# A change to a kernel

A Trainium2 kernel in raw Bass. Each change is traced through the code before it is run; then its result is given, and at the end why.

## The inputs

From the reference program:

~~~python
kernel_name = 'mk_seq_postln_d2_jaxref_r8_9cd775'
~~~

The reference program's inputs, by name, type and shape:

~~~text
L0_attn_x: float32 [1, 2048, 128]
L0_attn_Q_w: float32 [16, 128, 64]
L0_attn_Q_b: float32 [16, 64]
L0_attn_K_w: float32 [16, 128, 64]
L0_attn_K_b: float32 [16, 64]
L0_attn_V_w: float32 [16, 128, 64]
L0_attn_V_b: float32 [16, 64]
L0_attn_O_w: float32 [16, 64, 128]
L0_attn_O_b: float32 [128]
L0_ffn_w1_w: float32 [512, 128]
L0_ffn_w1_s: float32 [512]
L0_ffn_w2_w: float32 [512, 128]
L0_ffn_w2_s: float32 [512]
L0_ffn_h1_w: float32 [512, 512]
L0_ffn_h1_s: float32 [512]
L0_ffn_h2_w: float32 [512, 512]
L0_ffn_h2_s: float32 [512]
L0_ffn_w3_w: float32 [128, 512]
L0_ffn_w3_s: float32 [128]
L1_attn_wq: float32 [128, 128]
L1_attn_bq: float32 [128]
L1_attn_wk: float32 [128, 128]
L1_attn_bk: float32 [128]
L1_attn_wv: float32 [128, 128]
L1_attn_bv: float32 [128]
L1_attn_wo: float32 [128, 128]
L1_attn_bo: float32 [128]
L1_attn_wfq: float32 [128, 128]
L1_attn_bfq: float32 [128]
L1_attn_wfg: float32 [128, 128]
L1_attn_bfg: float32 [128]
L1_attn_up: float32 [16, 1, 8]
L1_attn_uz: float32 [16, 1, 8]
L1_ffn_W: float32 [128, 128]
L1_ffn_b: float32 [128]
L1_ffn_lora_down: float32 [4, 100]
L1_ffn_lora_up: float32 [50, 4]
L1_ffn_down_aux: float32 [100, 128]
L1_ffn_up_aux: float32 [128, 50]
~~~

## The kernel

This version passes the check below. Parts that the changes do not touch are left out, as marked.

~~~python
import math
from contextlib import ExitStack
import numpy as np
import concourse.bass as bass
from concourse import mybir
F32 = mybir.dt.float32
F16 = mybir.dt.float16
BF16 = mybir.dt.bfloat16
ALU = mybir.AluOpType
ACT = mybir.ActivationFunctionType
AX = mybir.AxisListType
P = 128
S = 2048
DM = 128
NT = S // P
QC = 512
NQ = S // QC
H0, D0 = 16, 64
H1, D1 = 16, 8
HID = 512
# ... lines 21 to 25 left out
def norm_block(nc, tag, yt, x_sb, xt, ident, out_dram=None, tokens_first=False):
    with ExitStack() as ctx:
        def sb(name, shape, dt):
            return ctx.enter_context(nc.sbuf_tensor(f"{name}_{tag}", shape, dt))
        def sem(name):
            return ctx.enter_context(nc.semaphore(f"{name}_{tag}"))
# ... lines 32 to 63 left out
        def _(act):
# ... lines 65 to 67 left out
            if out_dram is None:
                for g in range(4):
                    act.wait_ge(s_xp, g + 1)
                    act.activation(xt[:, g * QC:(g + 1) * QC], ps_t[:, g, :], ACT.Copy).then_inc(s_xc, 1)
                act.wait_ge(s_xc, 4)
        @block.vector
        def _(dve):
            done = [0]
            def link(ins):
                done[0] += 1
                ins.then_inc(s_dv, 1)
                dve.wait_ge(s_dv, done[0])
# ... lines 80 to 90 left out
            def apply(g):
# ... lines 92 to 99 left out
                for t in range(4):
                    n = 4 * g + t
                    dve.tensor_scalar(x_sb[:, n, :], y_tile(n), mv[:, n, 0:1], rstd[:, n:n + 1],
                                      ALU.subtract, ALU.mult).then_inc(s_n, 1)
# ... lines 104 to 108 left out
        if out_dram is not None:
            @block.sync
            def _(sp):
                for g in range(4):
                    sp.wait_ge(s_n, 4 * g + 4)
                    sp.dma_start(out_dram.rearrange("(t p) d -> p t d", p=P)[:, 4 * g:4 * g + 4, :],
                                 x_sb[:, 4 * g:4 * g + 4, :]).then_inc(s_out, 16)
                sp.wait_ge(s_out, 64)
def build(nc, a, out):
# ... lines 118 to 120 left out
    x_sb = persist.enter_context(nc.sbuf_tensor("x_sb", [P, NT, DM], F32))
    xt = persist.enter_context(nc.sbuf_tensor("xt", [P, S], F32))
    yt = persist.enter_context(nc.sbuf_tensor("yt", [P, S], F32))
    ident = persist.enter_context(nc.sbuf_tensor("ident", [P, P], F32))
    NH = HID // P
    LAYERS = (("w1", NH, 1), ("w2", NH, 1), ("h1", NH, NH), ("h2", NH, NH), ("w3", 1, NH))
    mid = ExitStack()
    wt = {n: mid.enter_context(nc.sbuf_tensor(f"wt_{n}", [P, i, o * P], F32)) for n, o, i in LAYERS}
    sc = {n: mid.enter_context(nc.sbuf_tensor(f"sc_{n}", [P, o], F32)) for n, o, i in LAYERS}
    with ExitStack() as ctx:
        def sb(name, shape, dt=F32):
            return ctx.enter_context(nc.sbuf_tensor(name, shape, dt))
        def psum(name, shape, dt=F32):
            return ctx.enter_context(nc.psum_tensor(name, shape, dt))
        def sem(name):
            return ctx.enter_context(nc.semaphore(name))
        NPAIR = H0 // 2
# ... lines 138 to 149 left out
        hi = {n: sb(f"{n}_hi", [P, 2, S], F16) for n in "qk"}
        lo = {n: sb(f"{n}_lo", [P, 2, S], F16) for n in "qk"}
# ... lines 152 to 263 left out
        def _(sp):
# ... lines 265 to 279 left out
            for u in range(NU):
# ... lines 281 to 283 left out
                for h in range(2):
                    for r in range(2):
                        row = 64 * h + 32 * r
# ... lines 287 to 323 left out
        def _(act):
            for n, dst in (("k", wk), ("q", wq), ("v", wv)):
                act.dma_start(dst[:, :, :], a[f"L0_attn_{n.upper()}_w"].rearrange("h m d -> m h d")).then_inc(s_ldw[n], 16)
            for g in (1, 3):
                act.wait_ge(s_xt, g + 1)
                act.activation(xt[:, g * QC:(g + 1) * QC], ps_e[:, g // 2, g % 2], ACT.Copy).then_inc(s_xtc, 1)
# ... lines 330 to 349 left out
            def copy_pv(u):
# ... lines 351 to 353 left out
                act.activation(pv_raw[:, u % 2], ps_o[:, :], ACT.Copy).then_inc(s_oc, 1)
# ... lines 355 to 385 left out
        def _(pe):
# ... lines 387 to 392 left out
            def values(out, p, g):
                for t in range(4):
                    mm = pe.matmul(out[:, t * P:(t + 1) * P], xt[:, (4 * g + t) * P:(4 * g + t + 1) * P],
                                   wv[:, 2 * p:2 * p + 2, :].rearrange("m h d -> m (h d)"), start=True, stop=True)
                return mm
            def max_products(b):
                u, t, c = BLOCKS[b]
                p, qc = divmod(u, NQ)
# ... lines 401 to 403 left out
                if p > 0 and b == BEND[u - 1] and qc == 0:
                    pe.wait_ge(s_yf, AT["qk", 8 * p + 7] + 1)
                for h in range(2):
                    rows = slice(D0 * h, D0 * h + D0)
                    mm = pe.matmul(ps_x[:, h, 0:w], hi["q"][rows, p % 2, (4 * qc + t) * P:(4 * qc + t + 1) * P],
                                   hi["k"][rows, p % 2, c * QC:c * QC + w], start=True, stop=c < qc)
                if c < qc:
                    mm.then_inc(s_xp, 1)
            def max_mask(b):
                u, t, c = BLOCKS[b]
                w = width(b)
                if c == u % NQ:
                    for h in range(2):
                        mm = pe.matmul(ps_x[:, h, w - P:w], identb[:, :], mask[:, :], start=False, stop=True)
                    mm.then_inc(s_xp, 1)
# ... lines 419 to 421 left out
            def use_y(op):
# ... lines 423 to 428 left out
                elif kind == "qk":
                    last = proj(ps_y[:, :], *divmod(i, 8))
                elif kind == "v":
                    last = values(ps_y, *divmod(i, 4))
# ... lines 433 to 451 left out
            def scores(turn, xs):
                u, kt = TURNS[turn]
                p, qc = divmod(u, NQ)
                o = off(qc, kt)
                keys = slice(kt * P, (kt + 1) * P)
                queries = slice(qc * QC + o, (qc + 1) * QC)
                out = ps_e[:, turn % 2]
                j = diag(qc, kt)
# ... lines 460 to 464 left out
                for n, (k_part, q_part) in enumerate(products):
                    for h in range(2):
                        rows = slice(D0 * h, D0 * h + D0)
                        mm = pe.matmul(out[:, h, o:], k_part["k"][rows, p % 2, keys], q_part["q"][rows, p % 2, queries],
                                       start=n == 0 and turn % 2 == 0, stop=n == 2 and j is None and turn % 2 == 1)
                if j is None and turn % 2 == 1:
                    mm.then_inc(s_st, 1)
                for b in xs:
                    max_products(b)
                if j is not None:
                    for h in range(2):
                        for b in range(o // P, j):
                            pe.matmul(out[:, h, b * P:(b + 1) * P], allneg[:, :], identb[:, :], start=False, stop=False)
                        mm = pe.matmul(out[:, h, j * P:(j + 1) * P], mask[:, :], identb[:, :], start=False,
                                       stop=turn % 2 == 1)
                    if turn % 2 == 1:
                        mm.then_inc(s_st, 1)
# ... lines 482 to 489 left out
            def maxima(turn, first):
                u, kt = TURNS[turn]
                o = off(u % NQ, kt)
                for h in range(2):
                    row = 64 * h + 32 * first
                    mm = pe.matmul(ps_e[:, turn % 2, h, o:], negone[row:row + 2, :], mrow[row:row + 2, u % 4, o:],
                                   start=first == 1, stop=first == 0)
                return mm
            def pv(turn):
                u, kt = TURNS[turn]
                p, qc = divmod(u, NQ)
                o = off(qc, kt)
                pe.wait_ge(s_ex, turn + 1)
                if kt == 0:
                    if u > 0:
                        pe.wait_ge(s_oc, u)
                    if p > 0 and qc == 0:
                        pe.wait_ge(s_yf, AT["v", 4 * p + 3] + 1)
                for h in range(2):
                    mm = pe.matmul(ps_o[D0 * h:D0 * h + D0, o:], v[:, p % 2, kt, D0 * h:D0 * h + D0],
                                   probs[:, turn % RING, h, o:], start=kt == 0, stop=kt == 4 * qc + 3,
                                   skip_group_check=True)
                mm.then_inc(s_pv, 1)
            pe.wait_ge(s_cst, 4)
            for g in range(4):
                pe.wait_ge(s_ldx[g], 16)
                for t in range(4):
                    tr = pe.transpose(ps_e[:, g // 2, g % 2, t * P:(t + 1) * P], x_sb[:, 4 * g + t, :], ident[:, :])
# ... lines 518 to 528 left out
            for p in range(NPAIR):
                mm = pe.matmul(ps_o[:, 0:1], wo[:, p, :], bv[:, p:p + 1], start=p == 0, stop=p == NPAIR - 1)
            mm.then_inc(s_ob, 1)
# ... lines 532 to 551 left out
        def _(dve):
# ... lines 553 to 559 left out
            for i in range(8):
                n, c = "kq"[i % 2], i // 2
                cols = slice(c * QC, (c + 1) * QC)
                dve.wait_ge(s_pjh, i + 1)
                dve.scalar_tensor_tensor(lo[n][:, 0, cols], ps_e[:, i % 4 // 2, i % 2], (bk if n == "k" else bq)[:, 0:1],
                                         hi[n][:, 0, cols], ALU.add, ALU.subtract).then_inc(s_pjl, 1)
# ... lines 566 to 571 left out
            def split_max(u):
# ... lines 573 to 579 left out
                dve.tensor_tensor(maxhl[:, :, 1, :], rowmax[:, :, :], maxhl[:, :, 0, :], ALU.subtract).then_inc(s_mhl, 1)
            def empty(op):
# ... lines 582 to 587 left out
                elif kind == "qk":
                    (p, i), c = divmod(i, 8), i % 8 // 2
                    name = "kq"[i % 2]
                    cols = slice(c * QC, (c + 1) * QC)
                    dve.wait_ge(s_hi, 8 * (p - 1) + i + 1)
                    dve.scalar_tensor_tensor(lo[name][:, p % 2, cols], ps_y[:, :], (bk if name == "k" else bq)[:, p:p + 1],
                                             hi[name][:, p % 2, cols], ALU.add, ALU.subtract).then_inc(s_yf, 1)
# ... lines 595 to 601 left out
                elif kind == "yo":
                    cols = slice(i % NQ * QC, (i % NQ + 1) * QC)
# ... lines 604 to 608 left out
                    dve.tensor_tensor(yt[:, cols], yt[:, cols], ps_y[:, :], ALU.add).then_inc(s_yf, 1)
# ... lines 610 to 614 left out
            dve.tensor_tensor(obias[:, :], ps_o[:, 0:1], bo[:, :], ALU.add).then_inc(s_ob, 1)
            dve.wait_ge(s_ob, 2)
            dve.wait_ge(s_xtc, 4)
            dve.tensor_scalar(yt[:, :], xt[:, :], obias[:, 0:1], None, ALU.add).then_inc(s_yi, 1)
# ... lines 619 to 626 left out
    NC = 4
    KB = S // NC
    HG = 4
    NG = H1 // HG
    HALF = S // 2
    Q_PART, K_PART = (0, 0, 0, 1, 1, 2), (0, 1, 2, 0, 1, 0)
    R_A = len(Q_PART) * D1
    R_W1, R_W0, R_M, R_END = R_A + 6, R_A + 9, R_A + 12, R_A + 14
    GR = R_M - R_A
    assert R_END <= 64
    NJ = 8
    JB = S // NJ
    qd = nc.dram_tensor("q_rows", (H1, R_A, S), BF16, kind="Internal").ap()
    kd = nc.dram_tensor("k_rows", (H1, R_A, S), BF16, kind="Internal").ap()
    gd = nc.dram_tensor("g_rows", (GR, NC, H1, S), BF16, kind="Internal").ap()
# ... lines 642 to 647 stand in the diff
        def psum(name, shape, dt=F32):
            return ctx.enter_context(nc.psum_tensor(name, shape, dt))
        def sem(name):
# ... lines 651 to 657 stand in the diff
        veps = sb("veps", [P, 4])
        root = sb("root", [P, 4])
        rstd = sb("rstd", [P, 4])
        t1 = sb("t1", [P, 4])
        xn = sb("xn", [P, 4, P])
        w1 = {n: sb(f"l1_{n}", [P, DM]) for n in ("wq", "wk", "wv", "wfq", "wfg")}
        col = {n: sb(f"l1_{n}", [P, 1]) for n in ("bq", "bk", "bfq", "bfg", "up", "uz")}
        bv = sb("l1_bv", [P, DM])
        mq = sb("mq", [P, 2, QC])
# ... lines 667 to 674 stand in the diff
        glop = sb("glop", [P, NQ])
# ... lines 676 to 681 stand in the diff
        uu = sb("uu", [P, NC, JB])
        f1 = sb("f1", [P, NC, JB])
        f0 = sb("f0", [P, NC, JB])
        gparts = {n: sb(f"parts_{n}", [P, 3, m, JB], BF16) for n, m in (("a", 1), ("w1", NC), ("w0", NC))}
        dj = sb("dj", [1, KB])
# ... lines 687 to 690 left out
        ps_h = [psum(f"ps_h{n}", [P, QC]) for n in range(2)]
        ps_t = psum("ps_t", [P, QC])
        ps_j = psum("ps_j", [P, QC])
        s_w = sem("s_w")
        s_i = sem("s_i")
# ... lines 696 to 701 stand in the diff
        s_rt = sem("s_rt")
        s_g = sem("s_g")
        s_ga = sem("s_ga")
        s_u = sem("s_u")
        s_gu = sem("s_gu")
# ... lines 707 to 709 left out
        s_jf = sem("s_jf")
        s_qs = sem("s_qs")
        s_pd = sem("s_pd")
        s_pq = sem("s_pq")
        s_pk = sem("s_pk")
# ... lines 715 to 717 left out
        s_ca = sem("s_ca")
        s_pp = sem("s_pp")
        s_sg = sem("s_sg")
        s_na = sem("s_na")
        s_f = sem("s_f")
# ... lines 723 to 728 stand in the diff
        T_USES += [("n1", NQ - 1)]
        T_AT = {use: 2 * n for n, use in enumerate(T_USES)}
        J_AT = {(kind, c): 4 * c + n for c in range(NQ) for n, kind in enumerate("qkvf")}
        J_AT.update({(kind, NQ - 1): 4 * (NQ - 1) + n for n, kind in enumerate("qfkv")})
        J_FREE = dict(J_AT)
        J_FREE.update({("k", NQ - 1): J_AT["q", NQ - 1] + 1, ("v", NQ - 1): J_AT["q", NQ - 1] + 2})
        U_W = {(c, o): 5 * c + o for c in range(NQ) for o in range(NH + 1)}
        CHUNK = [slice(c * QC, (c + 1) * QC) for c in range(NQ)]
        def j_bank(kind, c):
            return ps_j if c < NQ - 1 else {"q": ps_h[0], "f": ps_h[1], "k": ps_u[0], "v": ps_u[1]}[kind]
        block = ctx.enter_context(nc.Block())
        @block.sync
        def _(sp):
            for n in ("wq", "wk", "wv", "wfq", "wfg"):
                sp.dma_start(w1[n][:, :], a[f"L1_attn_{n}"]).then_inc(s_w, 16)
            with nc.allow_non_contiguous_dma(reason="small columns"):
                for n in ("bq", "bk", "bfq", "bfg"):
                    sp.dma_start(col[n][:, :], a[f"L1_attn_{n}"].rearrange("(m a) -> m a", a=1)).then_inc(s_w, 16)
                for n in ("up", "uz"):
                    sp.dma_start(col[n][:, :], a[f"L1_attn_{n}"].rearrange("h a d -> (h d) a")).then_inc(s_w, 16)
# ... lines 749 to 751 left out
            n_d = 0
            for j in range(2):
                for r in range(R_END - R_A):
                    src = r % 2 if r < 6 else 2 if r < 9 else 3 if r < 12 else 4
                    row = 64 * j + R_A + r
                    sp.dma_start(krows[row:row + 1].rearrange("a b h (c n) -> a (b h c) n", n=KB),
                                 crow[0:1, src:src + 1, :].to_broadcast([1, 2 * HG * HALF // KB, KB]))\
                        .then_inc(s_dr, 16)
                    n_d += 1
            for c in range(NQ):
# ... lines 762 to 769 stand in the diff
                        sp.wait_ge(s_hi[n], i + 1)
                    else:
# ... lines 772 to 780 stand in the diff
            pool.iota(dj[:, :], pattern=[[1, KB]], base=-(KB // 2), channel_multiplier=0,
                      allow_small_or_imprecise_dtypes=True).then_inc(s_i, 1)
            pool.wait_ge(s_i, 2)
            pool.affine_select(out=blk[:, :], in_=blk[:, :], compare_op=ALU.is_ge, fill=0.0,
                               base=0, pattern=[[-D1, H1]], channel_multiplier=1).then_inc(s_i, 1)
            pool.wait_ge(s_i, 3)
            pool.affine_select(out=blk[:, :], in_=blk[:, :], compare_op=ALU.is_ge, fill=0.0,
# ... lines 788 to 800 stand in the diff
            def to_tokens(norm, c):
                n = T_AT[norm, c]
                if n:
                    pe.wait_ge(s_tf, n)
                if norm == "n1":
                    pe.wait_ge(s_gu, U_W[c, NH] + 1)
# ... lines 807 to 814 left out
            def gate_up(c, o):
                n = NH * c + o
# ... lines 817 to 820 left out
                pe.matmul(ps_g[n % 2][:, :], wt["w1"][:, 0, o * P:(o + 1) * P], xt[:, CHUNK[c]], start=True, stop=True)\
# ... lines 822 to 825 left out
                pe.matmul(ps_u[m % 2][:, :], wt["w2"][:, 0, o * P:(o + 1) * P], xt[:, CHUNK[c]], start=True, stop=True)\
                    .then_inc(s_u, 1)
            def hidden(c, k, o):
                n = 2 * NH * c + NH * k + o
                if n >= 2:
                    pe.wait_ge(s_ha, n - 1)
                for i in range(NH):
                    if o == 0:
                        if k == 0:
                            pe.wait_ge(s_gu, U_W[c, i] + 1)
                        else:
                            pe.wait_ge(s_ha, 2 * NH * c + i + 1)
                    mm = pe.matmul(ps_h[n % 2][:, :], wt[("h1", "h2")[k]][:, i, o * P:(o + 1) * P],
                                   (act_a, act_b)[k][:, i, :], start=i == 0, stop=i == NH - 1)
                mm.then_inc(s_h, 1)
            def last_layer(c):
                m = U_W[c, NH]
                pe.wait_ge(s_gu, m - 1)
                for i in range(NH):
                    pe.wait_ge(s_ha, 2 * NH * c + NH + i + 1)
                    mm = pe.matmul(ps_u[m % 2][:, :], wt["w3"][:, i, :], act_c[:, i, :], start=i == 0, stop=i == NH - 1)
                mm.then_inc(s_u, 1)
            def project(kind, c):
                n = J_AT[kind, c]
                if c < NQ - 1:
                    if n:
                        pe.wait_ge(s_jf, n)
                elif kind == "f":
                    pe.wait_ge(s_jf, J_AT["q", c] + 1)
                if kind == "q":
                    if c == 0:
                        pe.wait_ge(s_w, 192)
                    pe.wait_ge(s_tf, T_AT["n1", c] + 2)
                out = j_bank(kind, c)
                if kind == "v":
                    for t in range(4):
                        mm = pe.matmul(out[:, t * P:(t + 1) * P], xt[:, (4 * c + t) * P:(4 * c + t + 1) * P],
                                       w1["wv"][:, :], start=True, stop=True)
                elif kind == "f":
                    mm = pe.matmul(out[:, :], w1["wfq"][:, :], mq[:, c % 2], start=True, stop=True)
                else:
                    mm = pe.matmul(out[:, :], w1["wq" if kind == "q" else "wk"][:, :], xt[:, CHUNK[c]], start=True, stop=True)
                mm.then_inc(s_jp, 1)
            to_tokens("n0", 0)
            to_features("n0", 0)
            for c in range(NQ):
                for o in range(NH):
# ... lines 873 to 875 left out
                for o in range(NH - 1):
# ... lines 877 to 879 left out
                hidden(c, 0, NH - 1)
# ... lines 881 to 883 left out
                if c > 0:
                    project("q", c - 1)
                hidden(c, 1, 1)
                if c > 0:
                    project("k", c - 1)
# ... lines 889 to 891 left out
                if c > 0:
                    project("v", c - 1)
                hidden(c, 1, 3)
                if c > 0:
                    project("f", c - 1)
                last_layer(c)
# ... lines 898 to 918 stand in the diff
                act.wait_ge(s_ve, n + 1)
                act.activation(root[:, :], veps[:, :], ACT.Sqrt).then_inc(s_rt, 1)
            def features_out(norm, c):
                act.wait_ge(s_tp, T_AT[norm, c] + 2)
                act.activation(xt[:, CHUNK[c]], ps_t[:, :], ACT.Copy).then_inc(s_tf, 1)
            def silu(c, o):
                n = NH * c + o
                act.wait_ge(s_g, n + 1)
                if n >= 2:
                    act.wait_ge(s_gu, U_W[divmod(n - 2, NH)] + 1)
                act.activation(gate[:, n % 2, :], ps_g[n % 2][:, :], ACT.Silu, scale=sc["w1"][:, o:o + 1]).then_inc(s_ga, 1)
            def gelu(c, k, o):
                n = 2 * NH * c + NH * k + o
                act.wait_ge(s_h, n + 1)
                if o == 0 and c > 0:
                    if k == 0:
                        act.wait_ge(s_h, 2 * NH * c)
                    else:
                        act.wait_ge(s_u, U_W[c - 1, NH] + 1)
                act.activation((act_b, act_c)[k][:, o, :], ps_h[n % 2][:, :], ACT.Gelu,
                               scale=sc[("h1", "h2")[k]][:, o:o + 1]).then_inc(s_ha, 1)
            def projected(kind, c):
                act.wait_ge(s_jp, J_AT[kind, c] + 1)
                if kind == "q":
                    if c >= 2:
                        act.wait_ge(s_qs, c - 1)
                    act.activation(mq[:, c % 2], j_bank(kind, c)[:, :], ACT.Identity, bias=col["bq"][:, 0:1]).then_inc(s_jf, 1)
                elif kind == "k":
                    if c >= 2:
# ... lines 948 to 954 stand in the diff
                for o in range(NH):
                    silu(c, o)
                if c > 0:
                    square_root(T_AT["n1", c - 1] // 2)
                for o in range(NH - 1):
# ... lines 960 to 962 left out
                gelu(c, 0, NH - 1)
# ... lines 964 to 966 left out
                if c > 0:
                    projected("q", c - 1)
                gelu(c, 1, 1)
                if c > 0:
                    projected("k", c - 1)
                gelu(c, 1, 2)
                if c + 1 < NQ:
                    features_out("n0", c + 1)
                gelu(c, 1, 3)
                if c > 0:
                    projected("f", c - 1)
            c = NQ - 1
# ... lines 979 to 994 stand in the diff
                act.activation(gparts[n][:, 0], src[:, :, :], ACT.Copy).then_inc(s_hi[n], 1)
            for n, src in (("a", na), ("w1", f1), ("w0", f0)):
                act.wait_ge(s_re[n], 1)
                act.activation(gparts[n][:, 1], src[:, :, :], ACT.Copy).then_inc(s_hi[n], 1)
        @block.vector
        def _(dve):
            done = [0]
            def link(ins):
                done[0] += 1
                ins.then_inc(s_dv, 1)
                dve.wait_ge(s_dv, done[0])
            def norm(name, c):
# ... lines 1007 to 1010 left out
                link(ins)
                for t in range(4):
                    ins = dve.bn_aggr(mv[:, t, :], stats[:, t, :])
                link(ins)
                dve.tensor_scalar(veps[:, :], mv[:, :, 1], EPS, None, ALU.add).then_inc(s_ve, 1)
                dve.wait_ge(s_rt, n // 2 + 1)
                dve.wait_ge(s_ve, n // 2 + 1)
                link(dve.reciprocal(rstd[:, :], root[:, :]))
                link(dve.tensor_tensor(t1[:, :], rstd[:, :], rstd[:, :], ALU.mult))
                link(dve.tensor_tensor(t1[:, :], t1[:, :], veps[:, :], ALU.mult))
                link(dve.tensor_scalar(t1[:, :], t1[:, :], -0.5, 1.5, ALU.mult, ALU.add))
                link(dve.tensor_tensor(rstd[:, :], rstd[:, :], t1[:, :], ALU.mult))
                for t in range(4):
                    ins = dve.tensor_scalar(xn[:, t, :], ps_t[:, t * P:(t + 1) * P], mv[:, t, 0:1], rstd[:, t:t + 1],
                                            ALU.subtract, ALU.mult)
                ins.then_inc(s_tf, 1)
            def gated(c, o):
                n, m = NH * c + o, U_W[c, o]
                dve.wait_ge(s_u, m + 1)
                dve.wait_ge(s_ga, n + 1)
                if c > 0 and o == 0:
                    dve.wait_ge(s_h, 2 * NH * (c - 1) + NH)
                dve.scalar_tensor_tensor(act_a[:, o, :], ps_u[m % 2][:, :], sc["w2"][:, o:o + 1], gate[:, n % 2, :],
                                         ALU.mult, ALU.mult).then_inc(s_gu, 1)
            def residual(c):
                m = U_W[c, NH]
                dve.wait_ge(s_u, m + 1)
                dve.scalar_tensor_tensor(yt[:, CHUNK[c]], ps_u[m % 2][:, :], sc["w3"][:, 0:1], xt[:, CHUNK[c]],
                                         ALU.mult, ALU.add).then_inc(s_gu, 1)
            def query(c):
                dve.wait_ge(s_jf, J_AT["q", c] + 1)
                dve.reduce_sum(glop[:, c:c + 1], mq[:, c % 2], AX.X)
                if c >= 2:
                    dve.wait_ge(s_pq, c - 1)
# ... lines 1045 to 1055 stand in the diff
                for t in range(4):
                    ins = dve.tensor_tensor(v1[:, 4 * c + t, :, 0:D1],
                                            j_bank("v", c)[:, t * P:(t + 1) * P].rearrange("p (h d) -> p h d", d=D1),
                                            bv[:, :].rearrange("p (h d) -> p h d", d=D1), ALU.add)
                ins.then_inc(s_jf, 1)
            norm("n0", 0)
            dve.memset(v1[:, :, :, D1:D1 + 1], 1.0)
            dve.memset(crow[0:1, 3, :], 1.0).then_inc(s_cr, 1)
            dve.memset(crow[0:1, 4, :], -1.0).then_inc(s_cr, 1)
            link(dve.memset(slide[:, :, :, :], 0.0))
            dve.wait_ge(s_i, 4)
            link(dve.tensor_tensor(dj2[:, :], dj[:, :], dj[:, :], ALU.mult))
            dve.tensor_copy(crow[0:1, 0, :], dj2[:, :]).then_inc(s_cr, 1)
            dve.tensor_copy(crow[0:1, 2, :], dj[:, :]).then_inc(s_cr, 1)
            dve.wait_ge(s_cr, 4)
            dve.tensor_tensor(crow[0:1, 1, :], dj2[:, :], crow[0:1, 0, :], ALU.subtract).then_inc(s_cr, 1)
# ... lines 1072 to 1078 stand in the diff
                if c > 0:
                    norm("n1", c - 1)
                if c + 1 < NQ:
                    norm("n0", c + 1)
                if c > 0:
# ... lines 1084 to 1091 left out
            link(dve.reduce_sum(glo[:, :], glop[:, :], AX.X))
            dve.tensor_scalar(glo[:, :], glo[:, :], 1.0 / S, None, ALU.mult).then_inc(s_gl, 1)
            dve.wait_ge(s_gp, 1)
            dve.tensor_tensor(cbias[:, :], ps_j[:, 0:1], fbias[:, :], ALU.add).then_inc(s_cb, 1)
# ... lines 1096 to 1098 left out
            link(dve.reciprocal(rz[:, :], sig[:, 1]))
            dve.scalar_tensor_tensor(na[:, 0, :], rz[:, :], -2.0 / (S * S), rz[:, :], ALU.mult, ALU.mult).then_inc(s_na, 1)
            dve.wait_ge(s_sg, 2)
            for c in range(NC):
                ins = dve.tensor_scalar(uu[:, c, :], sig[:, 0], float(S), float(c * KB + KB // 2), ALU.mult, ALU.subtract)
            link(ins)
            dve.wait_ge(s_na, 1)
            dve.scalar_tensor_tensor(f1[:, :, :], uu[:, :, :], -2.0, na[:, :, :].to_broadcast([P, NC, JB]), ALU.mult, ALU.mult)\
# ... lines 1107 to 1110 left out
            for i in range(2):
                for n, src in (("a", na), ("w1", f1), ("w0", f0)):
# ... lines 1113 to 1115 left out
                    dve.tensor_tensor(src[:, :, :] if i == 0 else gparts[n][:, 2], src[:, :, :], gparts[n][:, i], ALU.subtract)\
                        .then_inc(s_re[n], 1)
    ctxt = l1.enter_context(nc.sbuf_tensor("ctxt", [P, NT, DM], F32))
    with ExitStack() as ctx:
        def sb(name, shape, dt):
            return ctx.enter_context(nc.sbuf_tensor(name, shape, dt))
        def psum(name, shape, dt=F32):
            return ctx.enter_context(nc.psum_tensor(name, shape, dt))
        def sem(name):
            return ctx.enter_context(nc.semaphore(name))
        NU = NG * NQ
        TU = NT // 2
        EU = TU * HG
# ... lines 1129 to 1135 stand in the diff
        maxhl = sb("maxhl1", [P, 2, 2, HG * 4], BF16)
        maxrow = sb("maxrow1", [16 * HG, 2, P], BF16)
        identb = sb("identb1", [P, P], BF16)
        pv_raw = sb("pv_raw1", [P, 2, QC], F32)
        rden = sb("rden1", [P, 4, HG, 1], F32)
        ps_e = psum("ps_e1", [P, 2, 2, QC])
        ps_o = psum("ps_o1", [P, QC])
# ... lines 1143 to 1150 stand in the diff
        s_xf = sem("s_xf1")
        s_yp = sem("s_yp1")
        s_yf = sem("s_yf1")
        s_rm = sem("s_rm1")
        s_mhl = sem("s_mhl1")
# ... lines 1156 to 1161 left out
        def specials(turn):
            u, a = divmod(turn, TU)
# ... lines 1164 to 1191 left out
        Y_OF = {op[:2]: op[2] for ops in PLAN for op in ops if op[0] in ("fin", "mt")}
        Y_LAST = 1 + max(op[-1] for ops in PLAN for op in ops if op[0] != "x")
        X_DONE, Y_DONE = {}, {}
        for ops in PLAN:
            for op in ops:
# ... lines 1197 to 1225 stand in the diff
                    row = 64 * j + R_M
                    sp.dma_start(qrows[row:row + 2, u % 3, :, :, :].rearrange("r c h (t q) -> r (c h t) q", q=P),
                                 maxrow[:, u % 2, :]).then_inc(s_mrd[u % 2], 16)
            place_max(0)
            for u in range(NU):
                if u >= 1:
# ... lines 1232 to 1237 stand in the diff
                    place_max(u + 1)
        @block.scalar
        def _(act):
            def exps(e):
                turn, hh = divmod(e, HG)
# ... lines 1243 to 1245 left out
                act.activation(probs[:, HG * (turn % 2) + hh], ps_e[:, e % 2], ACT.Exp).then_inc(s_ex, 1)
            def copy_pv(u):
# ... lines 1248 to 1250 left out
                act.activation(pv_raw[:, u % 2], ps_o[:, :], ACT.Copy).then_inc(s_oc, 1)
            for turn in range(NU * TU):
                for hh in range(HG):
                    exps(HG * turn + hh)
                u, at = divmod(turn, TU)
# ... lines 1256 to 1259 left out
        def _(pe):
            def max_block(out, b):
                u, n = divmod(b, BU)
                (hh, t), k = divmod(n // NC, 4), n % NC
                j, c = k % 2, k // 2
                if n == 0:
                    pe.wait_ge(s_q[u % 3], 128 * (u // 3 + 1))
                    pe.wait_ge(s_k[u // NQ % 2], 32 * (u // NQ // 2 + 1))
                return pe.matmul(out, qrows[64 * j:64 * j + R_M, u % 3, c, hh, t * P:(t + 1) * P],
                                 krows[64 * j:64 * j + R_M, u // NQ % 2, hh, c * KB:(c + 1) * KB],
                                 start=True, stop=True)
            def ring(op):
                if op[0] == "x":
                    if op[3]:
                        pe.wait_ge(s_xf, op[3])
                    for i in range(op[2]):
                        mm = max_block(ps_x[:, i, :], op[1] + i)
                    mm.then_inc(s_xp, 1)
# ... lines 1278 to 1281 left out
                elif op[0] == "mt":
                    pe.wait_ge(s_mhl, op[1] + 1)
                    pe.wait_ge(s_yf, op[2])
                    pe.transpose(ps_yb[0:16 * HG, 0:P], maxhl[:, :, :, :].rearrange("p r c n -> p (r c n)"), identb[:, :])\
# ... lines 1286 to 1293 left out
            def scores(turn, hh):
                u, at = divmod(turn, TU)
                e = HG * turn + hh
# ... lines 1297 to 1300 left out
                for j in range(2):
                    mm = pe.matmul(ps_e[:, e % 2, j], krows[64 * j:64 * j + R_END, u // NQ % 2, hh, at * P:(at + 1) * P],
                                   qrows[64 * j:64 * j + R_END, u % 3, at * P // KB, hh, :], start=True, stop=True)
                mm.then_inc(s_st, 1)
            def pv(turn, j):
                u, at = divmod(turn, TU)
                pe.wait_ge(s_ex, HG * turn + HG)
                if at == 0 and j == 0 and u > 0:
                    pe.wait_ge(s_oc, u)
                for hh in range(HG):
                    mm = pe.matmul(ps_o[32 * hh:32 * hh + D1 + 1, :], v1[:, TU * j + at, HG * (u // NQ) + hh, :],
                                   probs[:, HG * (turn % 2) + hh, j, :], start=at == 0 and j == 0,
                                   stop=at == TU - 1 and j == 1, skip_group_check=True)
                mm.then_inc(s_pv, 1)
# ... lines 1315 to 1317 left out
            for turn, ops in enumerate(TURNS):
                rest = list(ops)
                for hh in range(HG):
                    scores(turn, hh)
                    for op in rest[:1]:
                        ring(op)
                    rest = rest[1:]
                    if hh % 2 == 0 and turn > 0:
                        pv(turn - 1, hh // 2)
                        if len(rest) > HG - 1 - hh:
                            ring(rest[0])
                            rest = rest[1:]
                for op in rest:
# ... lines 1331 to 1335 left out
        def _(dve):
            dve.memset(ps_o[:, :], 0.0).then_inc(s_cv, 1)
            dve.tensor_copy(identb[:, :], ident[:, :]).then_inc(s_cv, 1)
            def split_max(u):
# ... lines 1340 to 1346 left out
                peak = rowmax[:, :].rearrange("p (a n) -> p a n", a=1).to_broadcast([P, 2, HG * 4])
                dve.tensor_scalar(maxhl[:, 0], peak, HEADROOM, None, ALU.add).then_inc(s_rm, 1)
                dve.wait_ge(s_rm, 2 * u + 2)
                dve.scalar_tensor_tensor(maxhl[:, 1], peak, HEADROOM, maxhl[:, 0], ALU.add, ALU.subtract)\
                    .then_inc(s_mhl, 1)
            def ring(op):
# ... lines 1353 to 1360 left out
                elif op[0] == "mt":
# ... lines 1362 to 1364 left out
                    dve.tensor_copy(maxrow[:, op[1] % 2, :], ps_yb[0:16 * HG, 0:P]).then_inc(s_yf, 1)
                else:
                    g, qc = divmod(op[1], NQ)
                    dve.wait_ge(s_yp, op[2] + 1)
                    x = ps_y[:, :].rearrange("p (t h c) -> p t h c", h=HG, c=32)
                    if op[1] >= 1:
                        dve.wait_ge(s_yf, Y_OF["fin", op[1] - 1] + 1)
                    dve.reciprocal(rden[:, :, :, :], x[:, :, :, D1:D1 + 1]).then_inc(s_rd, 1)
                    dve.wait_ge(s_rd, op[1] + 1)
                    dve.tensor_tensor(ctxt[:, 4 * qc:4 * qc + 4, 32 * g:32 * g + 32]
                                      .rearrange("p t (h d) -> p t h d", d=D1), x[:, :, :, 0:D1],
                                      rden[:, :, :, :].to_broadcast([P, 4, HG, D1]), ALU.mult).then_inc(s_yf, 1)
# ... lines 1377 to 1385 left out
    with ExitStack() as ctx:
        def sem(name):
            return ctx.enter_context(nc.semaphore(name))
        wo = ctx.enter_context(nc.sbuf_tensor("l1_wo", [P, DM], F32))
        bo = ctx.enter_context(nc.sbuf_tensor("l1_bo", [P, 1], F32))
        xb = ctx.enter_context(nc.sbuf_tensor("x_bias", [P, S], F32))
        ct = ctx.enter_context(nc.sbuf_tensor("ct", [P, S], F32))
        ps = [ctx.enter_context(nc.psum_tensor(f"ps_wo{n}", [P, QC], F32)) for n in range(8)]
# ... lines 1394 to 1399 left out
        block = ctx.enter_context(nc.Block())
# ... lines 1401 to 1417 left out
        def _(act):
            for g in range(4):
                act.wait_ge(s_tp, g + 1)
                act.activation(ct[:, g * QC:(g + 1) * QC], ps[g][:, :], ACT.Copy).then_inc(s_tc, 1)
        @block.vector
        def _(dve):
            dve.wait_ge(s_w, 32)
            dve.tensor_scalar(xb[:, :], xt[:, :], bo[:, 0:1], None, ALU.add).then_inc(s_xb, 1)
            dve.wait_ge(s_xb, 1)
            for g in range(4):
                cols = slice(g * QC, (g + 1) * QC)
                dve.wait_ge(s_op, g + 1)
                dve.tensor_tensor(yt[:, cols], ps[4 + g][:, :], xb[:, cols], ALU.add).then_inc(s_oy, 1)
            dve.wait_ge(s_oy, 4)
    l1.close()
    norm_block(nc, "n2", yt, x_sb, xt, ident)
    with ExitStack() as ctx:
        def sb(name, shape):
            return ctx.enter_context(nc.sbuf_tensor(name, shape, F32))
        def sem(name):
            return ctx.enter_context(nc.semaphore(name))
# ... lines 1439 to 1452 left out
        xb = sb("x_bias2", [P, S])
        ps = [ctx.enter_context(nc.psum_tensor(f"ps_l{n}", [P, QC], F32)) for n in range(8)]
# ... lines 1455 to 1462 left out
        block = ctx.enter_context(nc.Block())
        TURN = ((w_raw, w_t, P, DM), (ua_raw, ua_t, P, UD), (lu_raw, lu_t, UD, RANK), (ld_raw, ld_t, RANK, DD))
        @block.sync
        def _(sp):
            for n, dst in (("W", w_raw), ("up_aux", ua_raw), ("lora_up", lu_raw), ("lora_down", ld_raw),
                           ("down_aux", da)):
                sp.dma_start(dst[:, :], a[f"L1_ffn_{n}"]).then_inc(s_w, 16)
# ... lines 1470 to 1472 left out
        def _(pe):
            pe.wait_ge(s_w, 96)
            for n, (raw, _, rows, cols) in enumerate(TURN):
                pe.transpose(ps[n][0:cols, 0:rows], raw[:, :], ident[0:rows, 0:rows]).then_inc(s_tp, 1)
# ... lines 1477 to 1487 left out
        def _(dve):
            dve.wait_ge(s_w, 96)
            dve.tensor_scalar(xb[:, :], xt[:, :], bcol[:, 0:1], None, ALU.add).then_inc(s_xb, 1)
            for n, (_, dst, rows, cols) in enumerate(TURN):
                dve.wait_ge(s_tp, n + 1)
                dve.tensor_copy(dst[:, :], ps[n][0:cols, 0:rows]).then_inc(s_tc, 1)
            for n, (dst, rows) in enumerate(((inner, RANK), (outer, UD))):
                dve.wait_ge(s_lp, n + 1)
                dve.tensor_copy(dst[:, :], ps[4 + n][0:rows, 0:DM]).then_inc(s_lc, 1)
            dve.wait_ge(s_lp, 3)
            dve.wait_ge(s_tc, 4)
            dve.tensor_tensor(w_t[:, :], w_t[:, :], ps[6][:, 0:P], ALU.add).then_inc(s_lc, 1)
            dve.wait_ge(s_xb, 1)
            for g in range(4):
                cols = slice(g * QC, (g + 1) * QC)
                dve.wait_ge(s_op, g + 1)
                dve.tensor_tensor(yt[:, cols], ps[g][:, :], xb[:, cols], ALU.add).then_inc(s_oy, 1)
# ... lines 1505 to 1521 left out
~~~

## The check

Each version is built for the chip and then run in the instruction-level simulator with its race detector on. The run must end, and the outputs must be finite and agree with the reference within bounds. A version can fail by a data race, a semaphore race, a deadlock, NaN or inf, wrong values, a read of memory that it has not written, or a refusal by the build. The simulator fills memory that was never written with NaN and refuses most reads of bytes that still belong to an earlier tile. The race detector takes semaphore waits and drains, with what follows from them, as order. Queue order serves between TensorE's matmuls and transposes, except in the row-tile case below; on another engine it does not order a compute instruction's write after an earlier compute instruction's read, whatever the distance. It also counts as data races, when nothing orders them, two engines on one PSUM bank and 32-partition quadrant, reads included; two matmuls from different row tiles of one tiling mode into one bank and quadrant; and two Pool instructions in which different Q7 cores both read or both write the same 16 partitions, the cores being counted from each operand's start partition. A wait on an engine's compute instruction covers its earlier compute instructions. Most reads of SBUF or PSUM bytes last written under another tensor's name are refused, padding included.

## Change 1, to the kernel above

~~~diff
--- before.py
+++ after.py
@@ -642,6 +642,27 @@
     l1 = ExitStack()
     v1 = l1.enter_context(nc.sbuf_tensor("v1", [P, NT, H1, D1 + 1], F32))
     krows = l1.enter_context(nc.sbuf_tensor("krows", [P, 2, HG, HALF], BF16))
+    qrows = l1.enter_context(nc.sbuf_tensor("qrows", [P, 3, 2, HG, QC], BF16))
+    s_q = [l1.enter_context(nc.semaphore(f"s_q{b}")) for b in range(3)]
+    s_k = [l1.enter_context(nc.semaphore(f"s_k{b}")) for b in range(2)]
+    def load_k(eng, g):
+        for j in range(2):
+            eng.dma_start(krows[64 * j:64 * j + R_A, g % 2],
+                          kd[HG * g:HG * g + HG, :, HALF * j:HALF * j + HALF].rearrange("h r s -> r h s"))\
+                .then_inc(s_k[g % 2], 16)
+    def load_q(eng, u):
+        g, qc = divmod(u, NQ)
+        for j in range(2):
+            for c in range(2):
+                eng.dma_start(qrows[64 * j:64 * j + R_A, u % 3, c, :, :],
+                              qd[HG * g:HG * g + HG, :, qc * QC:(qc + 1) * QC].rearrange("h r s -> r h s"))\
+                    .then_inc(s_q[u % 3], 16)
+    def load_g(eng, u):
+        g, qc = divmod(u, NQ)
+        for j in range(2):
+            for c in range(2):
+                eng.dma_start(qrows[64 * j + R_A:64 * j + R_M, u % 3, c, :, :],
+                              gd[:, 2 * j + c, HG * g:HG * g + HG, qc * QC:(qc + 1) * QC]).then_inc(s_q[u % 3], 16)
     with ExitStack() as ctx:
         def sb(name, shape, dt=F32):
             return ctx.enter_context(nc.sbuf_tensor(name, shape, dt))
@@ -651,7 +672,7 @@
             return ctx.enter_context(nc.semaphore(name))
         gate = sb("gate", [P, 2, QC])
         act_a = sb("act_a", [P, NH, QC])
-        act_b = sb("act_b", [P, NH, QC])
+        act_b = x_sb[:, :, :].rearrange("p (i t) d -> p i (t d)", i=NH)
         act_c = sb("act_c", [P, NH, QC])
         stats = sb("stats", [P, 4, 6])
         mv = sb("mv", [P, 4, 2])
@@ -667,8 +688,7 @@
         mk = sb("mk", [P, 2, QC])
         qs = sb("qs", [P, 2, QC])
         rest = sb("rest", [P, QC])
-        parts = {n: sb(f"parts_{n}", [P, 3, S], BF16) for n in "qk"}
-        cpre = sb("cpre", [P, S - QC])
+        parts = {n: sb(f"parts_{n}", [P, 2, 3, QC], BF16) for n in "qk"}
         cgate = sb("cgate", [P, S])
         blk = sb("blk", [P, H1])
         slide = sb("slide", [P, 2, 4, 5 * NJ])
@@ -676,6 +696,7 @@
         glo = sb("glo", [P, 1])
         fbias = sb("fbias", [P, 1])
         cbias = sb("cbias", [P, 1])
+        warm = sb("warm", [P, 1])
         sig = sb("sig", [P, 2, JB])
         rz = sb("rz", [P, JB])
         na = sb("na", [P, 1, JB])
@@ -696,6 +717,7 @@
         s_cr = sem("s_cr")
         s_dv = sem("s_dv")
         s_bl = sem("s_bl")
+        s_fb = sem("s_fb")
         s_tp = sem("s_tp")
         s_tf = sem("s_tf")
         s_ve = sem("s_ve")
@@ -723,6 +745,8 @@
         s_hi = {n: sem(f"s_hi_{n}") for n in ("a", "w1", "w0")}
         s_re = {n: sem(f"s_re_{n}") for n in ("a", "w1", "w0")}
         s_dr = sem("s_dr")
+        s_dg = sem("s_dg")
+        s_dp = {n: [sem(f"s_dp_{n}{c}") for c in range(NQ)] for n in "qk"}
         T_USES = [("n0", 0)]
         for c in range(NQ):
             T_USES += [("n1", c - 1)] * (c > 0) + [("n0", c + 1)] * (c + 1 < NQ)
@@ -762,8 +786,16 @@
                 for n, dst, split_done, order in (("q", qd, s_pq, Q_PART), ("k", kd, s_pk, K_PART)):
                     sp.wait_ge(split_done, c + 1)
                     for m, part in enumerate(order):
-                        sp.dma_start(dst[:, D1 * m:D1 * m + D1, CHUNK[c]], parts[n][:, part, CHUNK[c]]).then_inc(s_dr, 16)
-                        n_d += 1
+                        sp.dma_start(dst[:, D1 * m:D1 * m + D1, CHUNK[c]], parts[n][:, c % 2, part, :]).then_inc(s_dp[n][c], 16)
+            sp.wait_ge(s_dr, 16 * n_d)
+            for c in range(NQ):
+                sp.wait_ge(s_dp["k"][c], 96)
+            load_k(sp, 0)
+            for c in range(NQ):
+                sp.wait_ge(s_dp["q"][c], 96)
+            for u in range(3):
+                load_q(sp, u)
+            n_d = 0
             for n, row, rep in (("a", 0, 2), ("w1", 6, 1), ("w0", 9, 1)):
                 for i in range(3):
                     if i < 2:
@@ -772,9 +804,12 @@
                         sp.wait_ge(s_re[n], 2)
                     for r in range(rep):
                         src = gparts[n][:, i] if n != "a" else gparts[n][:, i].to_broadcast([P, NC, JB])
-                        sp.dma_start(gd[row + rep * i + r].rearrange("c h (j s) -> (h j) c s", s=JB), src).then_inc(s_dr, 16)
+                        sp.dma_start(gd[row + rep * i + r].rearrange("c h (j s) -> (h j) c s", s=JB), src).then_inc(s_dg, 16)
                         n_d += 1
-            sp.wait_ge(s_dr, 16 * n_d)
+            sp.wait_ge(s_dg, 16 * n_d)
+            for u in range(3):
+                load_g(sp, u)
+            load_k(sp, 1)
         @block.gpsimd
         def _(pool):
             pool.memset(blk[:, :], 1.0).then_inc(s_i, 1)
@@ -788,13 +823,15 @@
                                base=D1 - 1, pattern=[[D1, H1]], channel_multiplier=-1).then_inc(s_i, 1)
             for c in range(NQ):
                 pool.wait_ge(s_qs, c + 1)
-                pool.tensor_copy(parts["q"][:, 0, CHUNK[c]], qs[:, c % 2]).then_inc(s_pd, 1)
+                if c >= 2:
+                    pool.wait_ge(s_dp["q"][c - 2], 96)
+                pool.tensor_copy(parts["q"][:, c % 2, 0], qs[:, c % 2]).then_inc(s_pd, 1)
                 pool.wait_ge(s_pd, 3 * c + 1)
-                pool.tensor_tensor(qs[:, c % 2], qs[:, c % 2], parts["q"][:, 0, CHUNK[c]], ALU.subtract).then_inc(s_pd, 1)
+                pool.tensor_tensor(qs[:, c % 2], qs[:, c % 2], parts["q"][:, c % 2, 0], ALU.subtract).then_inc(s_pd, 1)
                 pool.wait_ge(s_pd, 3 * c + 2)
-                pool.tensor_copy(parts["q"][:, 1, CHUNK[c]], qs[:, c % 2]).then_inc(s_pd, 1)
+                pool.tensor_copy(parts["q"][:, c % 2, 1], qs[:, c % 2]).then_inc(s_pd, 1)
                 pool.wait_ge(s_pd, 3 * c + 3)
-                pool.tensor_tensor(parts["q"][:, 2, CHUNK[c]], qs[:, c % 2], parts["q"][:, 1, CHUNK[c]], ALU.subtract)\
+                pool.tensor_tensor(parts["q"][:, c % 2, 2], qs[:, c % 2], parts["q"][:, c % 2, 1], ALU.subtract)\
                     .then_inc(s_pq, 1)
         @block.tensor
         def _(pe):
@@ -898,21 +935,23 @@
             c = NQ - 1
             to_tokens("n1", c)
             to_features("n1", c)
-            for kind in "qfkv":
-                project(kind, c)
+            project("q", c)
+            project("f", c)
             pe.wait_ge(s_gl, 1)
             pe.matmul(ps_j[:, 0:1], w1["wfg"][:, :], glo[:, :], start=True, stop=True).then_inc(s_gp, 1)
+            project("k", c)
+            project("v", c)
             pe.wait_ge(s_bl, 2)
-            for j in range(NJ):
-                if j % 2 == 0:
-                    pe.wait_ge(s_ca, j // 2 + 1)
-                for m in range(2):
+            for m in (1, 0):
+                for j in range(NJ):
+                    if m == 1 and j % 2 == 0:
+                        pe.wait_ge(s_ca, j // 2 + 1)
                     for t in range(4):
                         mm = pe.matmul(ps_g[m][32 * t:32 * t + 32, 0:JB],
                                        slide[:, m, t, NJ - 1 - j:5 * NJ - 1 - j],
                                        cgate[:, j * JB:(j + 1) * JB], start=j == 0, stop=j == NJ - 1,
                                        skip_group_check=True)
-            mm.then_inc(s_pp, 1)
+                mm.then_inc(s_pp, 1)
         @block.scalar
         def _(act):
             def square_root(n):
@@ -948,7 +987,7 @@
                         act.wait_ge(s_pk, c - 1)
                     act.activation(mk[:, c % 2], j_bank(kind, c)[:, :], ACT.Identity, bias=col["bk"][:, 0:1]).then_inc(s_jf, 1)
                 else:
-                    act.activation(cpre[:, CHUNK[c]], j_bank(kind, c)[:, :], ACT.Copy).then_inc(s_jf, 1)
+                    act.activation(cgate[:, CHUNK[c]], j_bank(kind, c)[:, :], ACT.Copy).then_inc(s_jf, 1)
             square_root(0)
             features_out("n0", 0)
             for c in range(NQ):
@@ -979,16 +1018,18 @@
             square_root(T_AT["n1", c] // 2)
             features_out("n1", c)
             projected("q", c)
-            projected("k", c)
+            act.wait_ge(s_fb, 1)
+            act.activation(warm[:, :], fbias[:, :], ACT.Tanh)
             act.wait_ge(s_jf, J_AT["f", c - 1] + 1)
             act.wait_ge(s_cb, 1)
             for c in range(NQ):
                 if c == NQ - 1:
                     act.wait_ge(s_jp, J_AT["f", c] + 1)
-                act.activation(cgate[:, CHUNK[c]], cpre[:, CHUNK[c]] if c < NQ - 1 else j_bank("f", c)[:, :], ACT.Tanh,
+                act.activation(cgate[:, CHUNK[c]], cgate[:, CHUNK[c]] if c < NQ - 1 else j_bank("f", c)[:, :], ACT.Tanh,
                                bias=cbias[:, 0:1]).then_inc(s_ca, 1)
-            act.wait_ge(s_pp, 1)
+            projected("k", c)
             for m in (1, 0):
+                act.wait_ge(s_pp, 2 - m)
                 act.activation(sig[:, m], ps_g[m][:, 0:JB], ACT.Sigmoid).then_inc(s_sg, 1)
             for n, src, ready in (("a", na, 1), ("w1", f1, 1), ("w0", f0, 2)):
                 act.wait_ge(s_na if n == "a" else s_f, ready)
@@ -1045,11 +1086,13 @@
                 dve.tensor_scalar(qs[:, c % 2], mq[:, c % 2], 1.0 / math.sqrt(D1), None, ALU.mult).then_inc(s_qs, 1)
             def key(c):
                 dve.wait_ge(s_jf, J_FREE["k", c] + 1)
-                src, dst = mk[:, c % 2], parts["k"]
-                link(dve.tensor_copy(dst[:, 0, CHUNK[c]], src))
-                link(dve.tensor_tensor(rest[:, :], src, dst[:, 0, CHUNK[c]], ALU.subtract))
-                link(dve.tensor_copy(dst[:, 1, CHUNK[c]], rest[:, :]))
-                dve.tensor_tensor(dst[:, 2, CHUNK[c]], rest[:, :], dst[:, 1, CHUNK[c]], ALU.subtract).then_inc(s_pk, 1)
+                src, dst = mk[:, c % 2], parts["k"][:, c % 2]
+                if c >= 2:
+                    dve.wait_ge(s_dp["k"][c - 2], 96)
+                link(dve.tensor_copy(dst[:, 0], src))
+                link(dve.tensor_tensor(rest[:, :], src, dst[:, 0], ALU.subtract))
+                link(dve.tensor_copy(dst[:, 1], rest[:, :]))
+                dve.tensor_tensor(dst[:, 2], rest[:, :], dst[:, 1], ALU.subtract).then_inc(s_pk, 1)
                 dve.wait_ge(s_pk, c + 1)
             def value(c):
                 dve.wait_ge(s_jp, J_AT["v", c] + 1)
@@ -1072,7 +1115,8 @@
             dve.wait_ge(s_w, 192)
             for m, n in enumerate(("up", "uz")):
                 dve.tensor_scalar(slide[:, m, :, NJ - 1:5 * NJ - 1:NJ], blk[:, :].rearrange("p (t h) -> p t h", h=HG), col[n][:, 0:1], None, ALU.mult).then_inc(s_bl, 1)
-            link(dve.tensor_tensor(fbias[:, :], col["bfg"][:, :], col["bfq"][:, :], ALU.add))
+            dve.tensor_tensor(fbias[:, :], col["bfg"][:, :], col["bfq"][:, :], ALU.add).then_inc(s_fb, 1)
+            dve.wait_ge(s_fb, 1)
             for c in range(NQ):
                 for o in range(NH):
                     gated(c, o)
@@ -1129,7 +1173,6 @@
         BU = HG * 4 * NC
         LEAD = 8
         SLOTS = 2 * HG
-        qrows = sb("qrows", [P, 3, 2, HG, QC], BF16)
         probs = sb("probs1", [P, SLOTS, 2, QC], F32)
         maxpart = sb("maxpart1", [P, 2 * BU], F32)
         rowmax = sb("rowmax1", [P, HG * 4], F32)
@@ -1143,8 +1186,6 @@
         ps_x = psum("ps_x1", [P, 2, QC])
         ps_y = psum("ps_y1", [P, QC])
         ps_yb = ps_y[:, :].bitcast(BF16)
-        s_q = [sem(f"s_q{b}") for b in range(3)]
-        s_k = [sem(f"s_k{b}") for b in range(2)]
         s_mrd = [sem(f"s_mrd1{b}") for b in range(2)]
         s_cv = sem("s_cv1")
         s_xp = sem("s_xp1")
@@ -1197,29 +1238,9 @@
                 if op[0] in ("x", "y"):
                     for b in range(op[1], op[1] + op[2]):
                         (X_DONE if op[0] == "x" else Y_DONE)[b // BU] = op[3] + 1
-        def load_q(eng, u):
-            g, qc = divmod(u, NQ)
-            cols = slice(qc * QC, (qc + 1) * QC)
-            heads = slice(HG * g, HG * g + HG)
-            for j in range(2):
-                for c in range(2):
-                    eng.dma_start(qrows[64 * j:64 * j + R_A, u % 3, c, :, :],
-                                  qd[heads, :, cols].rearrange("h r s -> r h s")).then_inc(s_q[u % 3], 16)
-                    eng.dma_start(qrows[64 * j + R_A:64 * j + R_M, u % 3, c, :, :],
-                                  gd[:, 2 * j + c, heads, cols]).then_inc(s_q[u % 3], 16)
-        def load_k(eng, g):
-            for j in range(2):
-                eng.dma_start(krows[64 * j:64 * j + R_A, g % 2],
-                              kd[HG * g:HG * g + HG, :, HALF * j:HALF * j + HALF].rearrange("h r s -> r h s"))\
-                    .then_inc(s_k[g % 2], 16)
         block = ctx.enter_context(nc.Block())
         @block.sync
         def _(sp):
-            load_k(sp, 0)
-            load_q(sp, 0)
-            load_q(sp, 1)
-            load_q(sp, 2)
-            load_k(sp, 1)
             def place_max(u):
                 sp.wait_ge(s_yf, Y_OF["mt", u] + 1)
                 for j in range(2):
@@ -1232,6 +1253,7 @@
                     sp.wait_ge(s_st, EU * u)
                 if 1 <= u and u + 2 < NU:
                     load_q(sp, u + 2)
+                    load_g(sp, u + 2)
                 if u % NQ == 0 and 1 <= u // NQ and u // NQ + 1 < NG:
                     load_k(sp, u // NQ + 1)
                 if u + 1 < NU:
~~~

### Trace

1. Hunks in diff order:
- `qrows`, `s_q`, `s_k` and the loaders move to `l1`. The old `load_q` splits into `load_q` and `load_g`.
- `act_b` becomes a view of `x_sb`.
- `parts` shrinks to `[P, 2, 3, QC]`, and `cpre` goes.
- New: `warm`, `s_fb`, `s_dg`, and eight `s_dp`.
- SP: part DMAs count on `s_dp`, gate DMAs on `s_dg`. Loads are issued in the first L1 block.
- Pool and DVE `key` index `c % 2` and wait on `s_dp`.
- PE: the `glo` product goes before k and v. The `slide` loop runs m=1 first, with one `s_pp` per m.
- ACT: pre-gates go to `cgate`, there is a warm Tanh, `projected("k", c)` comes after the Tanhs, and `s_pp` waits `2 - m`.
- DVE: `fbias` counts on `s_fb`.
- Attention block: the old allocations and first loads go, and `load_g` is added.

2. Space per partition in the first L1 block. Added: `qrows` 3*2*4*512*2 = 24576, and `warm` 4. Removed: `act_b` 4*512*4 = 8192, `cpre` 1536*4 = 6144, and `parts` from 2*12288 to 2*6144, which is 12288. Removed total 26624. The peak here falls by about 2 KiB. In the attention block `qrows` only changes stack. It also stays live through the output-projection block, whose large tensors are `xb` and `ct` at 8192 each, well below this peak.

3. `act_b`: does the view have the right shape, and does anyone else want `x_sb`? NT=16 splits as i=4, t=4, and t*d = 512 = QC, contiguous, so `act_b[:, i, :]` is [128, 512]. Every read follows a gelu write through `s_ha`, and the name is still `x_sb`. Printed readers of `x_sb` are the L0 transposes, in an earlier block, and `norm_block`, whose `apply` rewrites all 16 tiles through `x_sb[:, n, :]`. The transposes in `to_tokens` are left out. The residual stream printed around them is `yt` and `xt`, so nothing shown needs the old `x_sb`.

4. Ring of `parts["q"]`. c=0 writes slot 0 and c=1 slot 1 without a wait. c=2 waits `s_dp["q"][0]` at 96. SP issues six DMAs per chunk (`Q_PART` has six entries), so 96 is the full count, and each chunk has its own semaphore. Is part 2 of slot 0, written by Pool at c=0 with only `s_pq`, ordered before Pool's rewrite at c=2? SP waited `s_pq >= 1` before those DMAs, and Pool waits on the DMAs. That chain closes it.

5. Ring of `parts["k"]`. `key(2)` waits `s_dp["k"][0]` at 96 and `key(3)` waits `[1]`; `K_PART` also has six entries. Can this cycle? SP reaches the k DMAs of chunk 1 after `s_pq >= 2` and `s_pk >= 2`. `s_pq >= 2` needs Pool c=1, which waits for no DMA, and `query(1)`. Pool c=2 needs q DMAs of chunk 0, behind only the constants and `s_pq >= 1`. All dependencies point backwards. The operand `dst[:, 0]` is [128, 512] and matches `src`.

6. DRAM reads after writes. The Trainium skill's DMA page says DMAs on one queue are not ordered, so a completion wait is needed. `load_k(sp, 0)` follows four `s_dp["k"]` waits at 96. `load_q` follows the four q waits. `load_g` follows `s_dg >= 16*n_d`, with n_d reset and counted 6+3+3 = 12. `load_k(sp, 1)` reads `kd`, already covered. The first `sp.wait_ge(s_dr, 16 * n_d)` covers 2*14 = 28 constant-row DMAs, the only ones left on `s_dr`.

7. Counts at the consumers. `s_q[0]` gets 4*16 from `load_q(0)` and 4*16 from `load_g(0)`, 128 as `128 * (u // 3 + 1)` expects. For u=3 another 128 come at loop u=1, giving 256, behind `sp.wait_ge(s_st, EU * u)`, so u=3 increments cannot stand in for u=0. The last load is u+2 = NU-1, also both halves. `s_k[0]` gets 32 and `s_k[1]` 32. Rows: `load_q` writes 0..47, `load_g` 48..59, `place_max` 60..61; no overlap.

8. Loads still in flight when the first L1 block ends: can they hit reused space? Their destinations `qrows` and `krows` and their semaphores belong to `l1`, which stays open. Their sources are DRAM tensors. `gparts`, which is released, was last read by DMAs waited through `s_dg`. PE waits `s_q` and `s_k` at n == 0 of each u.

9. PE order at c=3. `J_AT` gives q=12, f=13, k=14, v=15, and PE still produces q, f, k, v in `s_jp`. `glo` writes `ps_j`: is ACT's copy of f(2) out of `ps_j` finished? `project("f", 3)` waits `s_jf >= 13`, which needs ACT's q(3) increment, after f(2), and all of chunks 0..2. Then k and v go to `ps_u[0]` and `ps_u[1]`, whose `residual(3)` read is covered by `U_W[3, NH] + 1` = 20 in `to_tokens`.

10. ACT order. The Tanh loop needs `s_cb`, which needs DVE after `s_gp`, which needs PE after `s_gl`. Had `glo` stayed behind something waiting on k there could be a cycle, but PE waits for no ACT read of k. The loop leaves c=3, so `projected("k", c)` waits `s_jp >= 15` and `s_pk >= 2`. It gives `s_jf` its 14th increment, and `key(3)` waits `J_FREE["k", 3] + 1` = 14. Could `value(3)` on DVE supply that count? Its call stands in lines left out after `cbias` and untouched; `J_FREE` puts k before v. No printed line puts value first. If key is first, the 14 can only come from ACT.

11. Does DVE stall before `cbias` on key? The glo and cbias lines precede the omitted three lines. The in-loop keys belong to chunks 0..2. `query(3)` needs ACT's q(3) and `s_pq >= 2`, which Pool c=1 gives without waiting for a DMA, so `s_gl` is reached.

12. `cgate` in place: f copies for chunks 0..2 finish by the `s_jf >= 12` wait before the Tanh reads and overwrites the same access pattern. Chunk 3 reads `ps_h[1]` after `s_jp >= 14`. PE waits `s_ca` 1..4 in the m=1 pass; the m=0 pass inherits those.

13. `ps_g`: m=1 fills bank `ps_g[1]`, `s_pp` becomes 1, and ACT's sigmoid waits `2 - 1`. Meanwhile PE writes `ps_g[0]`. Can they collide? The PSUM page allows different banks, and each `[P, QC]` F32 tensor is 2 KiB, one bank. m=0 then waits 2. Each t owns its own quadrant, so `start=j == 0` clears only its own group.

14. `warm` reads `fbias` after `s_fb >= 1`, signalled by DVE long before; nothing reads `warm`. The replaced `link` kept its effect through `dve.wait_ge(s_fb, 1)`, and `done` still matches `s_dv`. DVE's `rz` reads `sig[:, 1]`, the first sigmoid; `sig[:, 0]` waits `s_sg >= 2`.

15. Weighing. No step found a fault. The riskiest new access is the early fill of `qrows` crossing a block boundary, closed by `pe.wait_ge(s_q[u % 3], 128 * (u // 3 + 1))` with 4+4 DMAs. Next is the later k increment on `s_jf`, which rests partly on unseen order. The forecast is a pass.

Verdict before the run: it passes the check (chance of passing: 85 in 100).

### Result

The version passed the check.

## Why change 1 passed

A near version failed with a semaphore race:

~~~text
SemaphoreRace: Pool (I-10787) waits for semaphore $178 s_dp_q >= 96, which can be met by SP (I-10653) (incremented it to 16), SP (I-10654) (incremented it to 32), SP (I-10655) (incremented it to 48), SP (I-10656) (incremented it to 64), SP (I-10657) (incremented it to 80), SP (I-10658) (incremented it to 96) and also by SP (I-10667) (incremented it to 112), SP (I-10668) (incremented it to 128), SP (I-10669) (incremented it to 144), SP (I-10670) (incremented it to 160), SP (I-10671) (incremented it to 176), SP (I-10672) (incremented it to 192): on hardware the wait may pass after either.
~~~

From that version to this one:

~~~diff
--- before.py
+++ after.py
@@ -747,5 +747,5 @@
         s_dr = sem("s_dr")
         s_dg = sem("s_dg")
-        s_dp = {n: sem(f"s_dp_{n}") for n in "qk"}
+        s_dp = {n: [sem(f"s_dp_{n}{c}") for c in range(NQ)] for n in "qk"}
         T_USES = [("n0", 0)]
         for c in range(NQ):
@@ -787,9 +787,11 @@
                     sp.wait_ge(split_done, c + 1)
                     for m, part in enumerate(order):
-                        sp.dma_start(dst[:, D1 * m:D1 * m + D1, CHUNK[c]], parts[n][:, c % 2, part, :]).then_inc(s_dp[n], 16)
+                        sp.dma_start(dst[:, D1 * m:D1 * m + D1, CHUNK[c]], parts[n][:, c % 2, part, :]).then_inc(s_dp[n][c], 16)
             sp.wait_ge(s_dr, 16 * n_d)
-            sp.wait_ge(s_dp["k"], 96 * NQ)
+            for c in range(NQ):
+                sp.wait_ge(s_dp["k"][c], 96)
             load_k(sp, 0)
-            sp.wait_ge(s_dp["q"], 96 * NQ)
+            for c in range(NQ):
+                sp.wait_ge(s_dp["q"][c], 96)
             for u in range(3):
                 load_q(sp, u)
@@ -823,5 +825,5 @@
                 pool.wait_ge(s_qs, c + 1)
                 if c >= 2:
-                    pool.wait_ge(s_dp["q"], 96 * (c - 1))
+                    pool.wait_ge(s_dp["q"][c - 2], 96)
                 pool.tensor_copy(parts["q"][:, c % 2, 0], qs[:, c % 2]).then_inc(s_pd, 1)
                 pool.wait_ge(s_pd, 3 * c + 1)
@@ -1087,5 +1089,5 @@
                 src, dst = mk[:, c % 2], parts["k"][:, c % 2]
                 if c >= 2:
-                    dve.wait_ge(s_dp["k"], 96 * (c - 1))
+                    dve.wait_ge(s_dp["k"][c - 2], 96)
                 link(dve.tensor_copy(dst[:, 0], src))
                 link(dve.tensor_tensor(rest[:, :], src, dst[:, 0], ALU.subtract))
~~~

The easiest place to break was the reuse of the two-slot `parts` ring. SP issues six DMAs per chunk and tensor, and chunks 0 and 1 can be in flight together: between them SP waits only for `split_done`, never for a DMA. Pool must not rewrite slot 0 at c=2 until chunk 0's six reads are complete.

The near version counted every chunk on one semaphore and waited `96 * (c - 1)`, which is 96 at c=2. The message says that 96 can be met by I-10653 to I-10658 or also by I-10667 to I-10672, likely the q DMAs of chunks 0 and 1. `s_dp = {n: [sem(f"s_dp_{n}{c}") for c in range(NQ)] for n in "qk"}` removes this: only six DMAs ever touch `s_dp["q"][0]`, so `pool.wait_ge(s_dp["q"][c - 2], 96)` is the full count of one chunk.

DVE's wait on `s_dp["k"]` had the same form. The message names only Pool, so a failure there is not run.

The deciding rule comes from the message and from the Trainium skill's DMA page: with two DMAs in flight on one semaphore, a later one's engine completions can fill an earlier one's count. The early `qrows` loads write and count on names held in `l1`, and PE waits for 128 per use.

On a chip. No chip run of this version is shown, and a pass in the simulator leaves that open.

The trace in hindsight. The forecast was right. Step 4 decided it, with "each chunk has its own semaphore" and six DMAs making 96 the full count; step 5 did the same for k. Neither said why one shared semaphore would fail. Recounted: 26624 against 24580 bytes, 28 constant DMAs, 12 gate DMAs, 128 per `s_q` use, `s_jf` 12 to 14. Steps 3 and 10 rested partly on left-out lines (the source of `to_tokens`, the place of `value(3)`); the pass settles both in the simulator only.

To carry over. When a buffer shrinks to a ring whose slots are freed by DMA completion, check whether DMAs of a later slot can be in flight on the semaphore that the reuse wait reads, ordered neither after that wait nor after the increments that it counts; if so, a partial running total does not show that the earlier slot is free.
